# A change to a kernel

A Trainium2 kernel in raw Bass. Each change is traced through the code before it is run; then its result is given, and at the end why.

## The inputs

From the reference program:

~~~python
kernel_name = 'mk_metaformer_d2_conv_nhwc1024_r4_06e03b'
~~~

The reference program's inputs, by name, type and shape:

~~~text
x: float32 [16, 16, 16, 256]
L0_conv_t: float32 [16]
L0_conv_weights1: float32 [16, 16, 16, 2]
L0_conv_ke_weights: float32 [4, 8, 32]
L0_conv_ke_bias: float32 [1, 1, 32]
L0_ffn_router_w: float32 [8, 256]
L0_ffn_gate_w: float32 [8, 512, 256]
L0_ffn_up_w: float32 [8, 512, 256]
L0_ffn_down_w: float32 [8, 256, 512]
L1_conv_entry_w: float32 [3, 3, 256, 128]
L1_conv_entry_s: float32 [128]
L1_conv_entry_b: float32 [128]
L1_conv_vqk_w: float32 [128, 16]
L1_conv_vqk_s: float32 [16]
L1_conv_vqk_b: float32 [16]
L1_conv_hqk_w: float32 [128, 16]
L1_conv_hqk_s: float32 [16]
L1_conv_hqk_b: float32 [16]
L1_conv_val_w: float32 [128, 128]
L1_conv_val_s: float32 [128]
L1_conv_val_b: float32 [128]
L1_conv_vca_w0: float32 [128, 32]
L1_conv_vca_wh: float32 [4, 32, 32]
L1_conv_vca_we: float32 [32, 128]
L1_conv_hca_w0: float32 [128, 32]
L1_conv_hca_wh: float32 [4, 32, 32]
L1_conv_hca_we: float32 [32, 128]
L1_conv_end_w: float32 [128, 128]
L1_conv_end_s: float32 [128]
L1_conv_end_b: float32 [128]
L1_conv_il_w: float32 [256, 128]
L1_conv_il_s: float32 [128]
L1_conv_il_b: float32 [128]
L1_ffn_w_router: float32 [8, 256]
L1_ffn_w1_stack: float32 [8, 256, 256]
L1_ffn_w2_stack: float32 [8, 256, 256]
L1_ffn_ws1: float32 [512, 256]
L1_ffn_ws2: float32 [256, 512]
~~~

## The kernel

This version passes the check below. Parts that the changes do not touch are left out, as marked.

~~~python
from contextlib import ExitStack
import numpy as np
import concourse.bass as bass
from concourse import mybir
ALU = mybir.AluOpType
ACT = mybir.ActivationFunctionType
AX_X = mybir.AxisListType.X
F32 = mybir.dt.float32
I32 = mybir.dt.int32
HALF = mybir.dt.float32r
P = 128
IMAGES, ROWS, COLS, C = 16, 16, 16, 256
TOKENS = IMAGES * ROWS * COLS
TILES = TOKENS // P
KC = C // P
HALVES = TILES // IMAGES
ROWS_T = ROWS // HALVES
MODES = 16
E = 8
ROUTE_M = 32
I0, I1, IS = 512, 256, 512
SPLIT_K = 2
F = 128
# ... lines 24 to 31 left out
CHUNKS, CHUNK_T = 4, 8
RING = 2
# ... lines 34 to 36 left out
def constants():
# ... lines 38 to 46 left out
    parts["ident"] = np.eye(P)
# ... lines 48 to 58 left out
    parts["freq"] = np.pad(freq[:, None], ((0, P - 2 * MODES), (0, 0)))
    parts["phase"] = np.pad(np.where(j >= MODES, np.pi / 2, 0.0)[:, None], ((0, P - 2 * MODES), (0, 0)))
    head = (np.arange(COLS)[None, :] % 4 == j[:, None] // 8)
    parts["head"] = np.pad(head, ((0, P - 2 * MODES), (0, 0)))
    for name, group in (("same_col", np.arange(P) % 8), ("same_row", np.arange(P) // COLS)):
# ... lines 64 to 66 left out
        parts[name + "_l"] = np.pad(left, ((0, P - 9), (0, 0)))
        parts[name + "_r"] = np.pad(right, ((0, P - 9), (0, 0)))
    arrays, where = {}, {}
    for name, a in parts.items():
        a = np.asarray(a, np.float32)
        kind = "konst_mix" if name in ("dft", "idft", "freq", "phase", "head", "row_of") else "konst_attn" if name[:5] == "same_" else "konst"
        at = sum(other.shape[1] for other in arrays.get(kind, []))
        where[name] = (kind, at, a.shape[1])
# ... lines 75 to 83 left out
def build(nc, A, out):
    _, where = constants()
    ctx = ExitStack()
    with ctx:
# ... lines 88 to 95 left out
        def sb(name, shape, dt=F32, on=ctx, side=None):
            return on.enter_context(nc.sbuf_tensor(name, shape, dt, side=side))
        def pb(name, width, on=ctx):
            return on.enter_context(nc.psum_tensor(name, [P, width], F32))
        konst = {}
        def place_tables(kind, on=ctx):
            konst[kind] = sb(f"{kind}_sb", [P, sum(w for k, _, w in where.values() if k == kind)], on=on)
        place_tables("konst")
        def K(name, parts=P):
            kind, at, w = where[name]
            return konst[kind][0:parts, at:at + w]
        x_life = ExitStack()
        x_res = sb("x_res", [P, TILES * C], on=x_life, side="right")
        x_dram = nc.dram_tensor("x_rows", (P, TILES * C), F32, kind="Internal").ap()
        h_dram = nc.dram_tensor("h_rows", (TOKENS, C), F32, kind="Internal").ap()
# ... lines 111 to 117 stand in the diff
        twice_mean = sb("twice_mean", [P, CHUNK_T])
        var_eps = sb("var_eps", [P, CHUNK_T])
        sqrt_v = sb("sqrt_v", [P, CHUNK_T])
# ... lines 121 to 123 left out
        choices = sb("choices", [P, HALVES * P])
        w_top = choices[:, 0:2 * TILES]
        pos_i = choices[:, 2 * TILES:4 * TILES].bitcast(I32)
        ids_i = choices[:, 4 * TILES:4 * TILES + TABLE_T].bitcast(I32)
        experts_i = sb("experts_i", [1, WORDS], I32)
        moe0, moe0_right = ExitStack(), ExitStack()
        with ExitStack() as raw:
            gate0_raw, up0_raw = (sb(f"{name}0_raw", [P, E * KC * I0], on=raw) for name in ("gate", "up"))
        gate0_low, up0_low = (sb(f"{name}0_low", [P, E * KC * I0], HALF, on=moe0) for name in ("gate", "up"))
        loads = {n: nc.alloc_semaphore(name=f"loaded_{n}") for n in ("konst_mix", "konst", *(f"x{c}" for c in range(CHUNKS)), *(f"xt{c}" for c in range(CHUNKS)), "spectral", "router0", "gate0_0", "gate0_1", "up0", "down0", "down0_plain", "router1", "conv", "attn")}
        def x_tile(j, width=C, n=1):
# ... lines 135 to 143 left out
        class Halves:
# ... lines 145 to 148 left out
            def share(self, n):
                left = len(self.pieces) - self.first
                each = -(-left // (IMAGES - 1))
# ... lines 152 to 160 left out
            def high(self, act, n):
# ... lines 162 to 165 left out
                nc.scalar.activation(self.pieces[n][1], self.whole(n), ACT.Copy).then_inc(self.high_done, 1)
            def low(self, dve, n):
                dve.wait_ge(self.high_done, n + 1)
                low_half(nc.vector, self.pieces[n][2], self.whole(n), self.pieces[n][1]).then_inc(self.low_done, 1)
# ... lines 170 to 175 stand in the diff
            def __init__(self, tag, on):
                self.work, *self.one_hot = [sb(f"{tag}_{n}", [P, TILES * E], on=on) for n in ("work", "one_hot0", "one_hot1")]
                self.top = [sb(f"{tag}_top{k}", [P, TILES], on=on) for k in range(2)]
                self.row = sb(f"{tag}_row", [P, TILES], on=on)
            def select(self, chain, n, logits):
                part = PARTS[n]
                tiles = slice(*part)
# ... lines 183 to 189 stand in the diff
                    chain(nc.vector.tensor_tensor(by_token(work, part), of, over_e(top[k]), ALU.is_equal))
                    chain(nc.vector.tensor_tensor(by_token(work, part), by_token(work, part), over_j(K("first_wins"), part), ALU.mult))
                    chain(nc.vector.reduce_max(row[:, tiles], by_token(work, part), AX_X))
                    chain(nc.vector.tensor_tensor(by_token(one_hot[k], part), by_token(work, part), over_e(row), ALU.is_equal))
                    if k == 0:
                        chain(nc.vector.scalar_tensor_tensor(out=by_token(masked, part), in0=by_token(one_hot[0], part), scalar=-BIG,
                                                             in1=logits, op0=ALU.mult, op1=ALU.add))
        def router_front(tag, choice, w_router, load, halves, logits_ps, first):
            with ExitStack() as on:
                s = {n: sem(f"{tag}_{n}") for n in ("var", "sqrt", "rstd", "xn_dve", "xn_act", "transposed", "copied", "routed", "logits_sb", "logits", "chain", "spilled")}
# ... lines 200 to 207 stand in the diff
                def _(sp):
                    rows = h_dram.rearrange("(j p) c -> p j c", p=P)
                    first(sp)
                    for n in range(IMAGES):
# ... lines 212 to 217 left out
                    sp.wait_ge(s["spilled"], IMAGES * 16)
                    for b in range(RING):
                        sp.wait_ge(s_stored[b], IMAGES // RING * 16)
                @block.scalar
                def _(act):
# ... lines 223 to 232 left out
                                             scale=rstds[:, t:t + 1]).then_inc(s["xn_act"], 1)
                    def copy(n):
                        act.wait_ge(s["transposed"], n + 1)
# ... lines 236 to 248 stand in the diff
                    for n in range(IMAGES):
# ... lines 250 to 261 stand in the diff
                        pe.wait_ge(s["xn_dve"], n + 1)
                        pe.wait_ge(s["xn_act"], n + 1)
                        if n >= RING:
                            pe.wait_ge(s["copied"], n - RING + 1)
                        for kc in range(KC):
                            for h in range(HALVES):
                                last = nc.tensor.transpose(bankT[n % RING][:, (kc * HALVES + h) * P:(kc * HALVES + h + 1) * P],
                                                           xn[n % RING][:, h * C + kc * P:h * C + (kc + 1) * P], K("ident"))
# ... lines 270 to 298 stand in the diff
                    st = stats[:, :].rearrange("p (t f) -> p t f", f=6)
                    def variances(c):
                        for t in range(CHUNK_T):
                            last = nc.vector.bn_stats(stats[:, 6 * t:6 * t + 6], x_tile(c * CHUNK_T + t))
# ... lines 303 to 311 left out
                    def deviations(c):
                        tiles = slice(c * CHUNK_T, (c + 1) * CHUNK_T)
# ... lines 314 to 318 left out
                        chain(nc.vector.tensor_tensor(rstds[:, tiles], rstd[:, :], newton[:, :], ALU.mult))
                        nc.vector.tensor_tensor(shift[:, tiles], twice_mean[:, :], rstds[:, tiles], ALU.mult).then_inc(s["rstd"], 1)
# ... lines 321 to 331 left out
                    for n in range(IMAGES):
                        if n + 1 < IMAGES and (n + 1) % 4:
# ... lines 334 to 336 left out
                        if n % 4 == 0 and n // 4 + 1 < CHUNKS:
                            variances(n // 4 + 1)
                        if n % 4 == 2 and n // 4 + 1 < CHUNKS:
# ... lines 340 to 347 stand in the diff
                s = {n: sem(f"{tag}_{n}") for n in ("tail_chain", "apart", "exp", "totals", "bases", "words", "packed", "filled")}
                s_equal, s_one_hot, s_spread = ([sem(f"{tag}_{n}{k}") for k in range(2)] for n in ("equal", "one_hot", "spread"))
                one_hot, top, row = choice.one_hot, choice.top, choice.row
                sums_ps = pb(f"{tag}_sums", 512, on=tail)
                ids_ps = pb(f"{tag}_ids", TABLE_T, on=tail)
                words_ps = pb(f"{tag}_words", 512, on=tail)
# ... lines 354 to 365 left out
                def tokens(t, at, width):
                    return t[:, at:at + BATCH].unsqueeze(2).broadcast_to([P, BATCH, width])
# ... lines 368 to 374 left out
                def _(act):
                    act.wait_ge(s["apart"], 1)
                    nc.scalar.activation(share[:, :], apart[:, :], ACT.Exp).then_inc(s["exp"], 1)
                    for n in range(TILES // BATCH):
                        for k in range(2):
                            act.wait_ge(s_equal[k], n + 1)
                            for i in range(BATCH):
                                part = at_tile[k][n % RING][:, i * TABLE_T:(i + 1) * TABLE_T]
                                last = nc.scalar.activation(part, part.bitcast(F32), ACT.Copy, scale=token[:, n * BATCH + i:n * BATCH + i + 1])
                            last.then_inc(s_one_hot[k], 1)
                @block.tensor
                def _(pe):
                    pe.wait_ge(s["totals"], 1)
                    totals = count[:, :].rearrange("p (e j) -> p e j", e=E)[:, :, TILES - 1]
                    nc.tensor.matmul(sums_ps[:, 0:E], K("before"), totals, start=True, stop=True)
                    nc.tensor.matmul(sums_ps[:, E:2 * E], K("ones"), totals, start=True, stop=True).then_inc(s["bases"], 1)
                    nc.tensor.matmul(ids_ps[:, :], K("ident"), zeros[:, :], start=True, stop=False)
# ... lines 392 to 398 left out
                    nc.tensor.matmul(ids_ps[:, :], K("ident"), zeros[:, :], start=False, stop=True).then_inc(s["filled"], 1)
                    pe.wait_ge(s["words"], 1)
                    nc.tensor.matmul(words_ps[0:1, 0:WORDS], etile[:, :], K("words"), start=True, stop=True).then_inc(s["packed"], 1)
                @block.vector
                def _(dve):
                    chain = Chain(dve, s["tail_chain"])
                    choice.select(chain, 1, logits)
                    nc.vector.memset(zeros[:, :], 0.0)
                    chain(nc.vector.tensor_tensor(by_token(chosen), by_token(one_hot[0]), by_token(one_hot[1]), ALU.add))
                    for e in range(E):
                        last = nc.vector.tensor_tensor_scan(count[:, e * TILES:(e + 1) * TILES], zeros[:, 0:TILES],
                                                            by_token(chosen)[:, :, e], 0.0, ALU.add, ALU.add)
                    last.then_inc(s["totals"], 1)
                    nc.vector.tensor_tensor(apart[:, :], top[1][:, :], top[0][:, :], ALU.subtract).then_inc(s["apart"], 1)
                    nc.vector.tensor_scalar(token[:, :], K("tile_base"), K("column"), None, ALU.add)
# ... lines 414 to 421 left out
                    chain(nc.vector.tensor_tensor(by_token(chosen), count[:, :].rearrange("p (e j) -> p j e", e=E),
                                                  over_j(offset[:, :]), ALU.add))
                    for k in range(2):
                        chain(nc.vector.tensor_tensor(one_hot[k][:, :], one_hot[k][:, :], chosen[:, :], ALU.mult))
                        chain(nc.vector.reduce_sum(pos[:, k * TILES:(k + 1) * TILES], by_token(one_hot[k]), AX_X))
# ... lines 427 to 431 left out
                    for n in range(TILES // BATCH):
                        for k in range(2):
# ... lines 434 to 436 left out
                            nc.vector.tensor_tensor(table(at_tile[k][n % RING]), K("ramp")[:, 0:TABLE_T].unsqueeze(1).broadcast_to([P, BATCH, TABLE_T]),
                                                    tokens(slot_tile, at_j, TABLE_T), ALU.is_equal)
                            nc.vector.tensor_tensor(table(at_row[k][n % RING]), K("ramp").unsqueeze(1).broadcast_to([P, BATCH, P]),
# ... lines 440 to 445 left out
                    chain(nc.vector.tensor_scalar(past[:, :], ends[:, :], K("column"), None, ALU.is_le))
# ... lines 447 to 452 left out
        def mlp(tag, n_tiles, hidden, up, down, gate=None, load=(), experts=True, sink=None, plain=None, follow=None):
            KI = hidden // P
            DEPTH = ROUND_T
            on = ExitStack()
            with on:
# ... lines 458 to 463 left out
                def operand(name, width, w):
                    dt = F32 if len(w) == 1 else HALF
                    return [[sb(f"{tag}_{name}{b}_{part}", [P, width], dt, on=on) for part in range(len(w))] for b in range(RING)]
                rows = [sb(f"{tag}_rows_sb{g}", [P, C], on=on) for g in range(DEPTH)]
                DEPTH_R = 2 * DEPTH
                routed = [sb(f"{tag}_routed_sb{g}", [P, C], on=on) for g in range(DEPTH_R)] if not experts else None
# ... lines 470 to 474 left out
                bankH = pb(f"{tag}_bankH", 512, on=on)
                bankA = pb(f"{tag}_bankA", 512, on=on)
                bankG = [pb(f"{tag}_bankG{b}", 512, on=on) for b in range(RING)]
                bankU = [pb(f"{tag}_bankU{b}", 512, on=on) for b in range(RING)] if gate is not None else bankG
                bankY = [pb(f"{tag}_bankY{b}", 512, on=on) for b in range(RING)]
# ... lines 480 to 488 left out
                def _(pool):
# ... lines 490 to 495 left out
                    else:
                        for j in range(n_tiles):
                            for k in range(2):
# ... lines 499 to 501 left out
                                nc.gpsimd.indirect_dma_start(
                                    routed[u % DEPTH_R][:, :], None, y_dram,
# ... lines 504 to 541 left out
                def _(pe):
# ... lines 543 to 547 left out
                    def turn_h(t, i):
                        pe.wait_ge(s_rows[i % DEPTH], (t - i) * (16 // DEPTH) + (i // DEPTH + 1) * 16)
                        pe.wait_ge(s["h_copied"], t + 1)
                        for kc in range(KC):
                            last = nc.tensor.transpose(bankH[:, kc * P:(kc + 1) * P], rows[i % DEPTH][:, kc * P:(kc + 1) * P], K("ident"))
                        last.then_inc(s["h_turned"], 1)
                    def turn_a(t, i):
                        pe.wait_ge(s["a"], t + 1 + RING)
                        pe.wait_ge(s["a_copied"], t + 1)
                        for k in range(KI):
                            last = nc.tensor.transpose(bankA[:, k * P:(k + 1) * P], a_sb[i % RING][:, k * P:(k + 1) * P], K("ident"))
# ... lines 559 to 608 left out
                def _(act):
                    act.sem_inc(s["h_copied"], 1)
                    act.sem_inc(s["y_copied"], RING)
                    def copy_h(t, i):
                        act.wait_ge(s["h_turned"], t + 1)
                        act.wait_ge(s["up"], t + 1)
                        nc.scalar.activation(hT[i % RING][0][:, :], bankH[:, 0:C], ACT.Copy) \
# ... lines 616 to 624 left out
                    def copy_a(t, i):
# ... lines 626 to 629 left out
                        nc.scalar.activation(aT[i % RING][0][:, :], bankA[:, 0:KS * P], ACT.Copy).then_inc(s["a_high"], 1)
                    def copy_y(t, i):
                        act.wait_ge(s["down"], t + 1 + RING)
                        act.wait_ge(s_stored[i % RING], (t - i) * (16 // RING) + i // RING * 16 + 16)
                        nc.scalar.activation(y_sb[i % RING][:, :], bankY[i % RING][:, 0:C], ACT.Copy).then_inc(s["y_copied"], 1)
# ... lines 635 to 707 left out
        class SharedLead:
            GROUP = 4
            GROUPS = TILES // GROUP
            KI = IS // P
            N = GROUP * P
# ... lines 713 to 720 left out
            def load(self, sp, g):
# ... lines 722 to 725 left out
                width = KC * self.N
                sp.dma_start(self.hT_raw[g % RING][:, :], ht_dram[:, g * width:(g + 1) * width]).then_inc(self.s_raw[g % RING], 16)
            def high_h(self, act, g):
# ... lines 729 to 733 left out
                nc.scalar.activation(self.hT[g % RING][0][:, :], self.hT_raw[g % RING][:, :], ACT.Copy).then_inc(self.s["h_high"], 1)
# ... lines 735 to 750 left out
        def shared(lead, ws2):
            GROUP, GROUPS, KI, N = lead.GROUP, lead.GROUPS, lead.KI, lead.N
            LEAD = KI + 2
            DEPTH = 8
            AHEAD_Y = DEPTH // 2
            with ExitStack() as on:
                s = dict(lead.s, **{n: sem(f"shared_{n}") for n in ("square", "a_high", "a_low", "down", "sum", "added", "stored")})
                s_routed = [sem(f"shared_routed{g}") for g in range(DEPTH)]
                routed = [sb(f"shared_y{g}", [P, C], on=on) for g in range(DEPTH)]
# ... lines 760 to 786 left out
                def _(pe):
                    def project_back(t):
# ... lines 789 to 792 left out
                        for k in range(KI):
                            at = k * N + t % GROUP * P
# ... lines 795 to 803 left out
                def _(act):
                    def activate(c):
# ... lines 806 to 815 left out
                        nc.scalar.activation(aT[g % RING][0][:, k * N:(k + 1) * N], a[k][:, :], ACT.Copy).then_inc(s["a_high"], 1)
# ... lines 817 to 856 left out
        def attention(on):
            PAIRS = IMAGES // 2
            PT = 2 * HALVES
            BATCH = IMAGES // 2
            GATE = 5
            W2 = COLS + 2
            IMG = (ROWS + 2) * W2
# ... lines 864 to 870 left out
            s.update({f"f_{n}": sem(f"moe1_{n}") for n in ("var", "log", "root", "xn", "turned", "copied", "logits", "logits_t", "turned_back", "kept")})
# ... lines 872 to 893 left out
            xT = sb("moe1_xT", [P, KC * 512], on=on)
            logits_t = sb("moe1_logits_t", [P, P], on=on)
# ... lines 896 to 956 left out
            def image(part, kc, n):
                at = (n // 2 % RING * KC + kc) * 2 * IMG + n % 2 * IMG
# ... lines 959 to 964 left out
            def _(sp):
# ... lines 966 to 976 left out
                for i in range(0, PAIRS + DRAIN):
# ... lines 978 to 991 left out
                    if has(i - 5):
                        width = KC * 512
                        sp.wait_ge(s["f_copied"], 2 * (i - 5) + 2)
                        sp.dma_start(ht_dram[:, (i - 5) * width:(i - 4) * width], xT[:, :]).then_inc(s_turned_out, 16)
# ... lines 996 to 1000 left out
                for b in range(RING):
                    sp.wait_ge(s_stored[b], IMAGES // RING * 16)
# ... lines 1003 to 1014 left out
            def _(pe):
                def turn(p, n):
# ... lines 1017 to 1023 left out
                    for kc in range(KC):
                        for h in range(HALVES):
                            at = (n * HALVES + h) * C + kc * P
                            last = nc.tensor.transpose(bankT[:, (kc * HALVES + h) * P:(kc * HALVES + h + 1) * P], xn_p[:, at:at + P], K("ident"))
                    last.then_inc(s["turned"], 1)
                def convolve(p, first, end):
# ... lines 1030 to 1036 left out
                    for step in range(first, end):
# ... lines 1038 to 1041 left out
                        at = ((dr * 3 + dc) * KC + kc) * F
# ... lines 1043 to 1081 left out
                        last = nc.tensor.transpose(bankP[ax][:, t * P:(t + 1) * P], expo[ax][:, t * P:(t + 1) * P], K("ident"))
# ... lines 1083 to 1121 left out
                        last = nc.tensor.transpose(bankX[:, t * P:(t + 1) * P], gated[:, t * P:(t + 1) * P], K("ident"))
# ... lines 1123 to 1131 left out
                def branch(i):
# ... lines 1133 to 1139 left out
                    for kc in range(KC):
                        at = kc * IMAGES + b * BATCH
                        last = nc.tensor.matmul(dst, pooled[:, at:at + BATCH], il_w[:, kc * F:(kc + 1) * F], start=False, stop=(kc == KC - 1))
                    last.then_inc(s["branch"], 1)
                def turn_rows(p, n):
# ... lines 1145 to 1148 left out
                    pe.wait_ge(s["lows"], min(2 * (p + 5) + 2, IMAGES))
# ... lines 1150 to 1168 left out
                def turn_logits(p):
                    if not has(p):
                        return
                    pe.wait_ge(s["f_logits_t"], p + 1)
                    nc.tensor.transpose(bankX[:, 0:P], logits_t[:, :], K("ident")).then_inc(s["f_turned_back"], 1)
# ... lines 1174 to 1226 left out
            def _(act):
                def normalise(p, tiles=WHOLE):
                    if not has(p):
                        return
                    act.wait_ge(s["rstd"], batch(p, tiles) + 1)
# ... lines 1232 to 1237 left out
                def roots(p, f, tiles=WHOLE):
                    cols = slice(tiles[0], tiles[-1] + 1)
                    if has(p):
                        act.wait_ge(s["var"], batch(p, tiles) + 1)
# ... lines 1242 to 1245 left out
                    if has(p):
                        act.wait_ge(s["log"], batch(p, tiles) + 1)
# ... lines 1248 to 1271 left out
                def copy_rows(p, n):
# ... lines 1273 to 1278 left out
                    nc.scalar.activation(xT[:, :].rearrange("p (k x) -> p k x", k=KC)[:, :, n * 256:(n + 1) * 256],
                                         bankT[:, :].rearrange("p (k x) -> p k x", k=KC), ACT.Copy).then_inc(s["f_copied"], 1)
                def copy_logits(p):
                    if not has(p):
                        return
                    act.wait_ge(s["f_logits"], p + 1)
                    nc.scalar.activation(logits_t[:, :], bankX[:, 0:P], ACT.Copy).then_inc(s["f_logits_t"], 1)
# ... lines 1286 to 1317 left out
                def copy_along(p):
# ... lines 1319 to 1323 left out
                    nc.scalar.activation(att_along[p % RING][:, :], bankP["along"][:, :], ACT.Copy).then_inc(s["along_sb"], 1)
                def copy_gated(p):
# ... lines 1326 to 1328 left out
                    nc.scalar.activation(val2[:, :], bankX[:, :], ACT.Copy).then_inc(s["gated_sb"], 1)
                def copy_feat2(p):
# ... lines 1331 to 1335 left out
                    nc.scalar.activation(feat2[:, :], bankX[:, :], ACT.Copy).then_inc(s["feat2"], 1)
                nc.scalar.preload_act_table_set("natural_log_exp_and_others")
                act.wait_ge(loads["conv"], 16)
                for n in range(W_PARTS):
                    nc.scalar.activation(w_half[0][:, w_part(n)], w_raw[:, w_part(n)], ACT.Copy).then_inc(s["w_high"], 1)
# ... lines 1341 to 1347 left out
                for i in range(0, PAIRS + DRAIN):
# ... lines 1349 to 1360 left out
                    copy_logits(i - 5)
# ... lines 1362 to 1372 left out
            def _(dve):
                chain = Chain(dve, s["chain"])
                def add_routed(p, k, tiles):
# ... lines 1376 to 1379 left out
                    for t in tiles:
# ... lines 1381 to 1386 left out
                def statistics(p, tiles=WHOLE):
                    if not has(p):
                        return
                    cols = slice(tiles[0], tiles[-1] + 1)
                    dve.wait_ge(s["sum"], place(p, 1, tiles[-1]) + 1)
                    for t in tiles:
# ... lines 1393 to 1403 left out
                def deviations(p, tiles=WHOLE):
                    if not has(p):
                        return
                    cols = slice(tiles[0], tiles[-1] + 1)
                    if p:
                        dve.wait_ge(s["xn"], p + 1)
                    dve.wait_ge(s["root"], batch(p, tiles) + 1)
# ... lines 1411 to 1555 left out
                def keep_logits(p):
# ... lines 1557 to 1559 left out
                    last = nc.vector.tensor_copy(logits1[:, p * PT * E:(p + 1) * PT * E].rearrange("p (t e) -> p t e", e=E),
                                                 bankX[:, 0:P].rearrange("p (t m) -> p t m", m=ROUTE_M)[:, :, 0:E])
                    last.then_inc(s["f_kept"], 1)
                def tables():
                    dve.wait_ge(loads["attn"], ATTN_LOADS * 16)
                    for ax in AXES:
                        for side in range(2):
                            last = nc.vector.tensor_copy(mask[ax][side][:, :], K(f"{table[ax]}_{'lr'[side]}", 9))
# ... lines 1568 to 1573 left out
                    nc.vector.tensor_copy(ones2[:, :], K("ones", 2))
                    chain(nc.vector.tensor_copy(bias_part[0][:, :], bias_raw[:, :]))
                    chain(low_half(nc.vector, bias_part[1][:, :], bias_raw[:, :], bias_part[0][:, :]))
                    chain(nc.vector.tensor_scalar(bias_raw[:, :], bias_part[0][:, :].bitcast(F32), K("ident", 2)[:, 0:1], None, ALU.mult))
                    nc.vector.scalar_tensor_tensor(out=bias_rows[:, :], in0=bias_part[1][:, :].bitcast(F32), scalar=K("ident", 2)[:, 1:2], in1=bias_raw[:, :],
# ... lines 1579 to 1613 left out
                JOINS = {(4, 0): (0,), (4, 1): (1, 2), (5, 1): (3,), (8, 0): (4,), (8, 1): (5,), (9, 1): (6, 7)}
                for i in range(0, PAIRS + DRAIN):
                    sum_rows(i - 2)
# ... lines 1617 to 1623 stand in the diff
                        join(p)
                    row_stats(i - 4, 0)
                    add_routed(i + 2, 0, range(PT // 2, PT))
# ... lines 1627 to 1663 left out
        with ExitStack() as on:
            HALF_T = TILES // 2
            HALF_B = IMAGES // 2
# ... lines 1667 to 1672 left out
            with ExitStack() as held:
                xT = sb("mix_xT", [P, KC * TOKENS], on=held)
# ... lines 1675 to 1697 left out
            gate0_high, up0_high = (sb(f"{name}0_high", [P, E * KC * I0], HALF, on=moe0) for name in ("gate", "up"))
            step = 1024
            weight_pieces = [((loads[where], 16), high[:, at:at + step], low[:, at:at + step], raw_w[:, at:at + step])
                             for name, high, low, raw_w in (("gate0", gate0_high, gate0_low, gate0_raw), ("up0", up0_high, up0_low, up0_raw))
                             for at in range(0, E * KC * I0, step)
                             for where in ([f"gate0_{at // (E * KC * I0 // 2)}"] if name == "gate0" else ["up0"])]
            halves0 = Halves("w0", weight_pieces, first=GATE_PIECES)
            bankT = [pb(f"mix_bankT{b}", 512, on=on) for b in range(RING)]
            spec_ps = pb("mix_spec", TILES * 2 * MODES, on=on)
            mix_ps = pb("mix_mix", MODES * 2 * TILES, on=on)
            small_ps = pb("mix_small", 512, on=on)
# ... lines 1709 to 1716 left out
            def _(sp):
                sp.dma_start(spectral[:, :], A["spectral"]).then_inc(loads["spectral"], 16)
                tokens = TOKENS // CHUNKS
                for c in range(CHUNKS):
                    sp.dma_start(xT[:, :].rearrange("p (k t) -> p k t", k=KC)[:, :, c * tokens:(c + 1) * tokens],
                                 A["xt"].rearrange("p (k t) -> p k t", k=KC)[:, :, c * tokens:(c + 1) * tokens]).then_inc(loads[f"xt{c}"], 16)
                    sp.dma_start(x_tile(c * CHUNK_T, n=CHUNK_T), A["x"][:, c * CHUNK_T * C:(c + 1) * CHUNK_T * C]).then_inc(loads[f"x{c}"], 16)
                sp.dma_start(router0[:, :], A["L0_ffn_router_w"]).then_inc(loads["router0"], 16)
# ... lines 1725 to 1730 left out
            def _(act):
                for kind in ("konst_mix", "konst"):
                    act.dma_start(konst[kind][:, :], A[kind]).then_inc(loads[kind], 16)
                def block_diagonal(r, w3, rows=range(ROWS_T)):
                    for t in rows:
                        last = nc.scalar.activation(bd[r][:, :].rearrange("p (m t o) -> p m t o", t=ROWS_T, o=COLS)[:, :, t, :], w3, ACT.Copy,
                                                    scale=K("row_of")[:, t:t + 1])
                    if rows[-1] == ROWS_T - 1:
                        last.then_inc(s["block_diag"], 1)
                def copy_columns(o):
# ... lines 1741 to 1743 left out
                    nc.scalar.activation(columns[o % RING][:, :], bankT[o % RING][0:2 * MODES, :], ACT.Copy).then_inc(s["columns"], 1)
# ... lines 1745 to 1776 left out
                for g in range(2):
                    act.wait_ge(s["turned"], g + 1)
                    nc.scalar.activation(turned[0][:, g * 512:(g + 1) * 512], bankT[g][:, :], ACT.Copy).then_inc(s["turned_high"], 1)
            @block.vector
            def _(dve):
# ... lines 1782 to 1784 left out
                so5 = spec[:, :].rearrange("p (m v b h) -> p v b h m", v=3, b=IMAGES, h=HALVES)
# ... lines 1786 to 1788 left out
                def gather_stats(c):
                    dve.wait_ge(loads[f"x{c}"], 16)
                    for t in range(CHUNK_T):
                        at = 6 * (c % 2 * CHUNK_T + t)
                        last = nc.vector.bn_stats(stats_h[:, at:at + 6], x_tile(c * CHUNK_T + t))
                    return last
                def variances(half, last):
                    tiles = slice(half * HALF_T, (half + 1) * HALF_T)
# ... lines 1797 to 1800 left out
                    nc.vector.tensor_scalar(means[:, tiles], twice_h[:, :], 0.5, None, ALU.mult)
# ... lines 1802 to 1805 left out
                def deviations(half):
                    tiles = slice(half * HALF_T, (half + 1) * HALF_T)
# ... lines 1808 to 1812 left out
                    chain(nc.vector.tensor_tensor(rstds[:, tiles], rstd_h[:, :], newton_h[:, :], ALU.mult))
                def normalise(half):
                    tiles = slice(half * HALF_T, (half + 1) * HALF_T)
                    dve.wait_ge(s["dft"], (half + 1) * (BLOCKS // 2))
                    nc.vector.scalar_tensor_tensor(out=dc_h[:, :], in0=means[:, tiles], scalar=-float(C), in1=ps_tile[:, tiles, 0],
                                                   op0=ALU.mult, op1=ALU.add)
                    chain(nc.vector.tensor_tensor(by_tile[:, tiles, :], ps_tile[:, tiles, :],
                                                  rstds[:, tiles].unsqueeze(2).broadcast_to([P, HALF_T, 2 * MODES]), ALU.mult))
                    chain(nc.vector.tensor_tensor(by_tile[:, tiles, 0], dc_h[:, :], rstds[:, tiles], ALU.mult))
                def spectrum(half, m0, m1):
# ... lines 1823 to 1828 left out
                    for n, (r, w) in enumerate(((0, 0), (1, 1), (0, 1), (1, 0))):
# ... lines 1830 to 1837 left out
                freq, phase = K("freq", 2 * MODES), K("phase", 2 * MODES)
# ... lines 1839 to 1856 left out
                nc.vector.tensor_tensor(emb_x[:, :].rearrange("j (t i) -> j t i", i=COLS),
                                        emb[:, :].unsqueeze(2).broadcast_to([2 * MODES, ROWS, COLS]),
                                        K("head", 2 * MODES).unsqueeze(1).broadcast_to([2 * MODES, ROWS, COLS]),
# ... lines 1860 to 1875 left out
                chain(nc.vector.tensor_copy(idft[0][:, :], K("idft")))
                low_half(nc.vector, idft[1][:, :], K("idft"), idft[0][:, :])
# ... lines 1878 to 1892 left out
                mp = mix_ps[:, :].rearrange("p (m r b h) -> p r b h m", r=2, b=IMAGES, h=HALVES)
                sc = scaled[:, :].rearrange("p (b h r m) -> p r b h m", h=HALVES, r=2, m=MODES)
                for g in range(2):
# ... lines 1896 to 1899 left out
                    for r in range(2):
                        nc.vector.tensor_tensor(sc[:, r, :, :, modes], mp[:, r, :, :, modes],
                                                rn[:, :, modes].unsqueeze(1).broadcast_to([P, IMAGES, HALVES, GROUP_M]),
# ... lines 1903 to 1907 left out
                for n in range(IMAGES):
# ... lines 1909 to 1913 left out
            def _(pe):
                dft = K("dft").rearrange("p (k f) -> p k f", k=KC)
                def transform(o):
# ... lines 1917 to 1920 left out
                    for kc in range(KC):
                        last = nc.tensor.matmul(bankT[o % RING][0:2 * MODES, :], dft[:, kc, :], xT[:, kc * TOKENS + o * 512:kc * TOKENS + (o + 1) * 512],
                                                start=(kc == 0), stop=(kc == KC - 1))
                    last.then_inc(s["rows"], 1)
                def turn_columns(o):
                    pe.wait_ge(s["columns"], o + 1)
                    for t in range(4):
                        j = o * 4 + t
                        last = nc.tensor.transpose(spec_ps[:, j * 32:(j + 1) * 32], columns[o % RING][:, t * P:(t + 1) * P], K("ident", 2 * MODES)[:, 0:2 * MODES])
# ... lines 1930 to 1958 left out
                for g in range(8):
                    last = nc.tensor.transpose(bankT[g // 4][:, g % 4 * P:(g % 4 + 1) * P], scaled[:, g * P:(g + 1) * P],
                                               K("ident"))
                    if g % 4 == 3:
                        last.then_inc(s["turned"], 1)
                for n in range(IMAGES):
# ... lines 1965 to 1974 left out
        down0_high = sb("down0_high", [P, E * SPLIT_K * C], HALF, on=moe0)
        with ExitStack() as raw:
            down0_raw = sb("down0_raw", [P, E * SPLIT_K * C], on=raw)
        down0_low = sb("down0_low", [P, E * SPLIT_K * C], HALF, on=moe0)
# ... lines 1979 to 1986 left out
        def load_plain(sp):
            for k in range(SPLIT_K, I0 // P):
                sp.dma_start(down0_plain[k - SPLIT_K][:, :].rearrange("p (e c) -> p e c", e=E), by_expert[:, :, k, :]).then_inc(loads["down0_plain"], 16)
        weight_pieces.extend(((loads["down0"], 16), down0_high[:, at:at + step], down0_low[:, at:at + step], down0_raw[:, at:at + step])
# ... lines 1991 to 2000 stand in the diff
        moe0.close()
        clear_semaphores()
        x_res = sb("x_res1", [P, TILES * C], side="right")
# ... lines 2004 to 2013 left out
        router1 = sb("router1_sb", [P, KC * ROUTE_M])
# ... lines 2015 to 2023 left out
        routing = ExitStack()
        choice = Choice("moe1", routing)
        logits1 = sb("moe1_logits", [P, TILES * E], on=routing)
        def halves_of(name, width):
            return [sb(f"{name}_{n}", [P, width], HALF, side="right") for n in range(2)]
        up1 = halves_of("up1", E * KC * I1)
        down1, ws1, ws2 = [], [], []
        with ExitStack() as on:
# ... lines 2032 to 2038 stand in the diff
            shared(lead, ws2)
def padded_pair(v, h, axis):
    pad = [(0, 0), (0, 0)]
    pad[axis] = (0, 32 - G)
    return np.ascontiguousarray(np.concatenate([np.pad(v, pad), np.pad(h, pad)], axis))
def block_diagonal(v, h):
    return np.ascontiguousarray(np.concatenate([np.concatenate([v, np.zeros_like(v)], 1), np.concatenate([np.zeros_like(h), h], 1)], 0))
def by_contracted_row(w):
    e, o, c = w.shape
    return np.ascontiguousarray(w.reshape(e, o, c // P, P).transpose(3, 0, 2, 1).reshape(P, -1))
def layouts(inputs):
    a = {k: np.asarray(v) for k, v in inputs.items()}
    t = np.ascontiguousarray
    return {
# ... lines 2053 to 2069 left out
        "out_rows": t(np.concatenate([a[f"L1_conv_{n}"] for n in ("end_s", "il_s", "val_s", "end_b", "il_b", "val_b")])[None]),
        "L1_ffn_w_router": by_contracted_row(np.pad(a["L1_ffn_w_router"], ((0, ROUTE_M - E), (0, 0)))[None]),
        "L1_ffn_ws1": by_contracted_row(a["L1_ffn_ws1"][None]),
# ... lines 2073 to 2079 stand in the diff
    }
def kernel(**inputs):
    import concourse.bacc as bacc
# ... lines 2083 to 2089 left out
    return r.results[0]["out"].reshape(IMAGES, ROWS, COLS, C)
~~~

## The check

Each version is built for the chip and then run in the instruction-level simulator with its race detector on. The run must end, and the outputs must be finite and agree with the reference within bounds. A version can fail by a data race, a semaphore race, a deadlock, NaN or inf, wrong values, a read of memory that it has not written, or a refusal by the build. The simulator fills memory that was never written with NaN and refuses most reads of bytes that still belong to an earlier tile.

## Change 1, to the kernel above

~~~diff
--- before.py
+++ after.py
@@ -111,7 +111,7 @@
         branch_dram = nc.dram_tensor("branch_rows", (IMAGES, F), F32, kind="Internal").ap()
         ht_dram = nc.dram_tensor("h_turned", (P, KC * TOKENS), F32, kind="Internal").ap()
         y_dram = nc.dram_tensor("y_rows", (SLOT_TILES * P, C), F32, kind="Internal").ap()
-        router0 = sb("router0_sb", [P, KC * E])
+        router0 = sb("router0_sb", [P, KC * ROUTE_M])
         stats = sb("stats", [P, CHUNK_T * 6])
         means = sb("means", [P, TILES])
         rstds = sb("rstds", [P, TILES])
@@ -170,6 +170,8 @@
         PARTS = ((0, 3 * TILES // 4), (3 * TILES // 4, TILES))
         def by_token(t, part=(0, TILES)):
             return t[:, part[0] * E:part[1] * E].rearrange("p (j e) -> p j e", e=E)
+        def by_pair(t, part):
+            return t[:, part[0] * ROUTE_M:part[1] * ROUTE_M].rearrange("p (j m) -> p j m", m=ROUTE_M)[:, :, 0:E]
         def over_j(t, part=(0, TILES)):
             return t.unsqueeze(1).broadcast_to([P, part[1] - part[0], E])
         class Choice:
@@ -183,7 +185,6 @@
                 work, one_hot, masked, top, row = self.work, self.one_hot, self.one_hot[1], self.top, self.row
                 def over_e(t):
                     return t[:, tiles].unsqueeze(2).broadcast_to([P, part[1] - part[0], E])
-                logits = logits.rearrange("p (j e) -> p j e", e=E)
                 for k in range(2):
                     of = logits if k == 0 else by_token(masked, part)
                     chain(nc.vector.reduce_max(top[k][:, tiles], of, AX_X))
@@ -200,8 +201,8 @@
                 s_stored = [sem(f"{tag}_stored{b}") for b in range(RING)]
                 xT = [sb(f"{tag}_xT{b}", [P, KC * HALVES * P], on=on) for b in range(RING)]
                 bankT = [pb(f"{tag}_bankT{b}", 512, on=on) for b in range(RING)]
-                bankL = [pb(f"{tag}_bankL{b}", HALVES * P, on=on) for b in range(RING)]
-                logits_t = choices[0:E, :]
+                bankL = [pb(f"{tag}_bankL{b}", P, on=on) for b in range(RING)]
+                logits_t = [choices[:, b * P:(b + 1) * P] for b in range(RING)]
                 shift = sb(f"{tag}_shift", [P, TILES], on=on)
                 block = on.enter_context(nc.Block())
                 @block.sync
@@ -236,13 +237,11 @@
                         if n >= RING:
                             act.wait_ge(s["routed"], n - RING + 1)
                         nc.scalar.activation(xT[n % RING][:, :], bankT[n % RING][:, :], ACT.Copy).then_inc(s["copied"], 1)
-                    def copy_logits(n):
-                        if n < 0:
-                            return
-                        act.wait_ge(s["routed"], n + 1)
-                        if n:
-                            act.wait_ge(s["logits"], n)
-                        nc.scalar.activation(logits_t, bankL[n % RING][0:E, :], ACT.Copy).then_inc(s["logits_sb"], 1)
+                    def copy_logits(q):
+                        act.wait_ge(s["routed"], 2 * q + 2)
+                        if q >= RING:
+                            act.wait_ge(s["logits"], q - RING + 1)
+                        nc.scalar.activation(logits_t[q % RING], bankL[q % RING][:, :], ACT.Copy).then_inc(s["logits_sb"], 1)
                     root(0)
                     normalise(0)
                     normalise(1)
@@ -250,12 +249,13 @@
                         for piece in halves.share(n):
                             halves.high(act, piece)
                         copy(n)
-                        copy_logits(n - 1)
+                        if n % 2 == 0 and n:
+                            copy_logits(n // 2 - 1)
                         if n + RING < IMAGES:
                             normalise(n + RING)
                         if n % 4 == 1 and n // 4 + 1 < CHUNKS:
                             root(n // 4 + 1)
-                    copy_logits(IMAGES - 1)
+                    copy_logits(IMAGES // 2 - 1)
                 @block.tensor
                 def _(pe):
                     def transpose(n):
@@ -270,29 +270,27 @@
                         last.then_inc(s["transposed"], 1)
                     def route(n):
                         pe.wait_ge(s["copied"], n + 1)
-                        if n >= RING:
-                            pe.wait_ge(s["logits_sb"], n - RING + 1)
+                        q = n // 2
+                        if n % 2 == 0 and q >= RING:
+                            pe.wait_ge(s["logits_sb"], q - RING + 1)
                         for kc in range(KC):
-                            last = nc.tensor.matmul(bankL[n % RING][0:E, :], w_router[:, kc * E:(kc + 1) * E],
-                                                    xT[n % RING][:, kc * HALVES * P:(kc + 1) * HALVES * P], start=(kc == 0), stop=(kc == KC - 1))
+                            for h in range(HALVES):
+                                at = (n % 2 * HALVES + h) * ROUTE_M
+                                last = nc.tensor.matmul(bankL[q % RING][at:at + ROUTE_M, :], w_router[:, kc * ROUTE_M:(kc + 1) * ROUTE_M],
+                                                        xT[n % RING][:, (kc * HALVES + h) * P:(kc * HALVES + h + 1) * P], start=(kc == 0), stop=(kc == KC - 1))
                         last.then_inc(s["routed"], 1)
-                    def turn_logits(n):
-                        if n < 0:
-                            return
-                        pe.wait_ge(s["logits_sb"], n + 1)
-                        for h in range(HALVES):
-                            t = n * HALVES + h
-                            at = t % PARTS[0][1] * E
-                            last = nc.tensor.transpose(logits_ps[t // PARTS[0][1]][:, at:at + E], logits_t[:, h * P:(h + 1) * P], K("ident", E)[:, 0:E])
-                        last.then_inc(s["logits"], 1)
+                    def turn_logits(q):
+                        pe.wait_ge(s["logits_sb"], q + 1)
+                        nc.tensor.transpose(logits_ps[:, q * P:(q + 1) * P], logits_t[q % RING], K("ident")).then_inc(s["logits"], 1)
                     pe.wait_ge(loads[load], 16)
                     transpose(0)
                     for n in range(IMAGES):
                         if n + 1 < IMAGES:
                             transpose(n + 1)
                         route(n)
-                        turn_logits(n - 1)
-                    turn_logits(IMAGES - 1)
+                        if n % 2 == 1 and n > 1:
+                            turn_logits(n // 2 - 1)
+                    turn_logits(IMAGES // 2 - 1)
                 @block.vector
                 def _(dve):
                     chain = Chain(dve, s["chain"])
@@ -340,8 +338,8 @@
                             deviations(n // 4 + 1)
                         if n % 4 == 3 and n + 1 < IMAGES:
                             normalise(n + 1)
-                    dve.wait_ge(s["logits"], PARTS[0][1] // HALVES)
-                    choice.select(chain, 0, logits_ps[0][:, 0:PARTS[0][1] * E])
+                    dve.wait_ge(s["logits"], PARTS[0][1] // (2 * HALVES))
+                    choice.select(chain, 0, by_pair(logits_ps, PARTS[0]))
         def router_tail(tag, choice, logits, late=None):
             BATCH = 4
             with ExitStack() as tail:
@@ -1617,7 +1615,7 @@
                     sum_columns(i - 3)
                     add(i - 4)
                     if i == PAIRS + DRAIN - 1:
-                        choice.select(chain, 0, logits1[:, 0:PARTS[0][1] * E])
+                        choice.select(chain, 0, by_token(logits1, PARTS[0]))
                     add_routed(i + 2, 0, range(0, PT // 2))
                     leaky(i - 2, 0)
                     for p in JOINS.get((i, 0), ()):
@@ -1991,10 +1989,10 @@
                              for at in range(0, E * SPLIT_K * C, step))
         with ExitStack() as routing:
             choice = Choice("moe0", routing)
-            logits_ps = [pb(f"moe0_logits{n}", 512, on=routing) for n in range(2)]
+            logits_ps = pb("moe0_logits", TILES * ROUTE_M, on=routing)
             router_front("moe0", choice, router0, "router0", halves0, logits_ps, load_down)
             end_x_life()
-            router_tail("moe0", choice, logits_ps[1][:, 0:(TILES - PARTS[0][1]) * E], load_plain)
+            router_tail("moe0", choice, by_pair(logits_ps, PARTS[1]), load_plain)
         mlp("experts0", SLOT_TILES, I0, [up0_high, up0_low], [down0_high, down0_low], [gate0_high, gate0_low],
             (("down0_plain", (I0 // P - SPLIT_K) * 16),), plain=down0_plain)
         moe0_right.close()
@@ -2032,7 +2030,7 @@
             attention(on)
         clear_semaphores()
         with routing:
-            router_tail("moe1", choice, logits1[:, PARTS[1][0] * E:PARTS[1][1] * E])
+            router_tail("moe1", choice, by_token(logits1, PARTS[1]))
         with ExitStack() as held:
             lead = SharedLead(ws1, held)
             mlp("experts1", SLOT_TILES, I1, up1, down1, follow=lead)
@@ -2073,7 +2071,7 @@
         "L1_ffn_ws2": by_contracted_row(a["L1_ffn_ws2"][None]),
         "L1_ffn_w1_stack": by_contracted_row(a["L1_ffn_w1_stack"]),
         "L1_ffn_w2_stack": by_contracted_row(a["L1_ffn_w2_stack"]),
-        "L0_ffn_router_w": by_contracted_row(a["L0_ffn_router_w"][None]),
+        "L0_ffn_router_w": by_contracted_row(np.pad(a["L0_ffn_router_w"], ((0, ROUTE_M - E), (0, 0)))[None]),
         "L0_ffn_gate_w": by_contracted_row(a["L0_ffn_gate_w"]),
         "L0_ffn_up_w": by_contracted_row(a["L0_ffn_up_w"]),
         "L0_ffn_down_w": by_contracted_row(a["L0_ffn_down_w"]),
~~~

### Trace

1. Hunks in order.
 - `router0` widens from KC*E to KC*ROUTE_M = 64 columns.
 - `by_pair` is new: a view of 32-column groups that keeps the first 8 columns.
 - `select` no longer rearranges `logits`, so callers pass 3-D views.
 - `bankL` is now 128 columns wide, and `logits_t` becomes two [128,128] slices of `choices`.
 - `copy_logits(q)` on ACT works per pair of images, with new counts on `routed`, `logits` and `logits_sb`.
 - ACT calls it at even n > 0 and once at the end.
 - PE `route` writes four 32-partition blocks of `bankL[q % RING]`; `turn_logits(q)` is one 128x128 transpose into `logits_ps`.
 - DVE waits on `logits` for PARTS[0][1] // (2*HALVES).
 - moe1's `select` and `router_tail` callers pass `by_token`.
 - `logits_ps` becomes one PSUM tensor of TILES*ROUTE_M columns in place of two of 512.
 - The host pads `L0_ffn_router_w` to 32 rows.

2. Constants: TOKENS = 4096, TILES = 32, HALVES = 2, KC = 2, PARTS = ((0,24),(24,32)). There are 8 pairs, and pair q covers tiles 4q to 4q+3. The padded weight is [1,32,256], so `by_contracted_row` gives [128,64] with column kc*32 + e. `router0` is [128,64] and its DMA fills all of it; `w_router[:, kc*ROUTE_M:(kc+1)*ROUTE_M]` matches. SBUF grows by 192 bytes per partition.

3. Do the four accumulation groups in one bank damage each other? The order in `route` is kc0 h0 (start), kc0 h1 (start), kc1 h0, kc1 h1, and the outputs begin at partition 0 or 32 for even n, 64 or 96 for odd n. The Trainium skill's PSUM page says that a first matmul clears bits over the bank times the quadrants it writes, and that groups in different quadrants are independent. Each group owns one quadrant of 32 partitions. Different column tiles may also use one bank at a time. The four groups stay intact, and all 128 partitions are written before ACT reads them.

4. Can ACT read `bankL` while PE refills it? For q = 0, `copy_logits(0)` waits `routed` >= 2, after route(0) and route(1). Route(4), q = 2, waits `logits_sb` >= 1, which is copy 0. Route(5) follows on PE. Route(14), q = 7, waits `logits_sb` >= 6, which is copy 5 of the same buffer. That reuse is ordered. Whether two 512-byte `bankL` tensors share a bank depends on `psum_tensor` placement, which is not printed.

5. `logits_t[b]` lies in `choices`, which has 256 columns, so b = 0 and 1 fill it exactly. Copy q >= 2 waits `logits` >= q-1, which is turn q-2, the last reader of that slot. Turn q waits `logits_sb` >= q+1. Aliases `w_top`, `pos_i` and `ids_i` have no writer printed inside the front block.

6. Does the new schedule deadlock? ACT at n = 2 does copy(2), then copy_logits(0), needing route(1). PE reaches route(1) after transpose(2), whose xn_act comes from `normalise(2)` at ACT n = 0. PE at n = 3 does route(3), then turn(0), needing `logits_sb` 1 from ACT n = 2. A middle trip: ACT n = 8 does copy_logits(3), needing `routed` 8 and `logits` 2; turn(1) ran at PE n = 5. The last: PE n = 15 does turn(6), with `logits_sb` 7 from ACT n = 14; ACT's final copy_logits(7) needs `routed` 16 and `logits` 6, turn(5) at PE n = 13; then turn(7). No cycle appears, and `logits` ends at 8.

7. Layout after the transpose: pair q lands at columns q*128, with tile j = 4q + i at q*128 + 32i = 32j. `by_pair` slices from part[0]*32 with stride 32 and keeps 8. Part 0 is columns 0 to 767, part 1 columns 768 to 1023. Values match the reference tile order. DVE waits 24 // 4 = 6, so pairs 0 to 5 and tiles 0 to 23 have been written. In moe1, `by_token(logits1, PARTS[0])` and `by_token(logits1, PARTS[1])` are the same columns with the same split as before.

8. Do PE writes still share a bank with DVE reads? A bank is 512 fp32 columns, and `logits_ps` has 1024. A 128-column output must fit within one bank; assuming the bank-aligned placement that two whole banks imply, pairs 0 to 3 (tiles 0 to 15) sit in the first bank and pairs 4 to 7 (tiles 16 to 31) in the second. The select of part 0 reads tiles 0 to 23, so it reads columns 512 to 767 of the second bank. Turns 6 and 7 write columns 768 to 1023 of that same bank on all four quadrants. The old code put t // 24 in separate tensors, so part 0 had a 512-column bank of its own.

9. Is there an order between those two? DVE runs `dve.wait_ge(s["logits"], ...)` with 6 and then `reduce_max(top[k][:, tiles], of, AX_X)`. Six increments mean turn(5), issued at PE n = 13. Turn(6) follows route(15) and waits `logits_sb` >= 7; turn(7) waits `logits_sb` >= 8. Both counts come from ACT copies that wait on `routed` and `logits`, never on a DVE read of `logits_ps`. PE's waits on DVE are `xn_dve` in `transpose`, posted before the select. Nothing holds turns 6 and 7 until the select has read.

10. Could DVE instead happen to come later? Its last `normalise(15)` has to precede transpose(15), then copy(15) on ACT, route(15), turn(6), copy_logits(7), turn(7). After posting `xn_dve` 16, DVE has at most its remaining low-half pieces, partly left out, and those wait only on `high_done`, which ACT raises before its final copies. Then it enters the select, which reads `logits` in `reduce_max`, `is_equal` and the `scalar_tensor_tensor`. The two streams run in the same stretch of time. The Trainium skill's PSUM page states that PE writing and VectorE reading one bank and quadrant collide even at disjoint columns, and that hardware does not arbitrate.

11. Part 1 is read in the tail, after the front's block has ended, so only the part 0 read is exposed.

12. Weighing: layout, weight padding, quadrant groups, buffer reuse and schedule all hold. The open fault is the second bank of `logits_ps`, read by DVE for tiles 16 to 23 while PE writes tiles 24 to 31 with no semaphore between. The columns differ, so the values would come out right if only addresses counted, which leaves some room. The forecast is a PSUM bank conflict between PE and DVE.

Verdict before the run: it fails with a data race (chance of passing: 19 in 100).

### Result

The version failed with a data race.

~~~text
PsumBankConflict: PSUM bank conflict (core 0): PE WRITE(moe0_logits) and the earlier DVE READ(moe0_logits) both use PSUM bank 1, partitions 0-31, and nothing orders them: the earlier instruction is DVE instruction #251 and engine PE is only synchronized with DVE instructions through #249.
Prior Instruction I-1301 : DVE TensorTensor wait:S[moe0_chain]>=33 out=[dt.float32@moe0_work_set:[[256, 128], [1, 192]]] in=[dt.float32@moe0_logits_set:[[1024, 128], [32, 24], [1, 8]], dt.float32@moe0_top0_set:[[32, 128], [1, 24], [0, 8]]] op=AluOpType.is_equal  update:S[moe0_chain]++1
Current Instruction I-1089 :  PE Matmult wait:S[moe0_logits_sb]>=7 out=[dt.float32@moe0_logits_set+768:[[1024, 128], [1, 128]]] in=[dt.float32@konst_sb_set:[[562, 128], [1, 128]], dt.float32@choices_set:[[256, 128], [1, 128]]] start_tensor_calc=True stop_tensor_calc=True is_transpose=True tile_size=(128, 128) tile_position=(0, 0)  update:S[moe0_logits]++1
~~~

## Trying a fix

Steps 8 and 9 found this: I-1301 is select's `is_equal` reading `moe0_logits` tiles 0 to 23, and I-1089, waiting `moe0_logits_sb` >= 7, is `turn_logits(6)` writing at column 768, also bank 1. Part 1 needs its own bank; a longer DVE wait would instead postpone the early select.

~~~diff
--- before.py
+++ after.py
@@ -282,5 +282,7 @@
                     def turn_logits(q):
                         pe.wait_ge(s["logits_sb"], q + 1)
-                        nc.tensor.transpose(logits_ps[:, q * P:(q + 1) * P], logits_t[q % RING], K("ident")).then_inc(s["logits"], 1)
+                        pairs = PARTS[0][1] // (2 * HALVES)
+                        at = q % pairs * P
+                        nc.tensor.transpose(logits_ps[q // pairs][:, at:at + P], logits_t[q % RING], K("ident")).then_inc(s["logits"], 1)
                     pe.wait_ge(loads[load], 16)
                     transpose(0)
@@ -340,5 +342,5 @@
                             normalise(n + 1)
                     dve.wait_ge(s["logits"], PARTS[0][1] // (2 * HALVES))
-                    choice.select(chain, 0, by_pair(logits_ps, PARTS[0]))
+                    choice.select(chain, 0, by_pair(logits_ps[0], PARTS[0]))
         def router_tail(tag, choice, logits, late=None):
             BATCH = 4
@@ -1990,8 +1992,8 @@
         with ExitStack() as routing:
             choice = Choice("moe0", routing)
-            logits_ps = pb("moe0_logits", TILES * ROUTE_M, on=routing)
+            logits_ps = [pb(f"moe0_logits{n}", width, on=routing) for n, width in enumerate((1024, 512))]
             router_front("moe0", choice, router0, "router0", halves0, logits_ps, load_down)
             end_x_life()
-            router_tail("moe0", choice, by_pair(logits_ps, PARTS[1]), load_plain)
+            router_tail("moe0", choice, by_pair(logits_ps[1], (0, TILES - PARTS[0][1])), load_plain)
         mlp("experts0", SLOT_TILES, I0, [up0_high, up0_low], [down0_high, down0_low], [gate0_high, gate0_low],
             (("down0_plain", (I0 // P - SPLIT_K) * 16),), plain=down0_plain)
~~~

Pairs 0 to 5 fill 768 columns of the first tensor; pairs 6 and 7 fill 256 of the second. Widths of 1024 and 512 are whole banks, so turns 6 and 7 no longer touch a bank that the part 0 select reads. The front needs seven banks of eight if each `bankL` takes one. Left-out PSUM tensors in the tail, or a numerical fault the race hid, are the remaining risks, and both look small. Chance of passing: 90 in 100.

The patched version passed the check.

The pass bears out the separation: turns 6 and 7 now write a bank that the part 0 `select` does not read, though the patched version was not run on a chip. The patch cures the fault without a new wait and keeps the early select. It gives up one more PSUM bank while the moe0 routing lasts. Raising the DVE wait on `logits` to `IMAGES // 2` would be another place to mend, untested.

## Why change 1 failed

The rule is the Trainium skill's on PSUM: two engines must not use one bank and quadrant at once, even in disjoint columns. Before the change, `logits_ps[t // PARTS[0][1]]` kept the columns of part 1 in a tensor and bank of their own, so the early select needed no order against the last turns.

A chip would be exposed too: the skill measured an error and wrong data for overlapping accesses. This overlap was not run there.

The trace in hindsight. The forecast was right. Steps 8 and 9 decided it: the bank arithmetic, then the missing order between `logits` >= 6 and turns 6 and 7.

Step 8 is loose in "it reads columns 512 to 767": `by_pair` keeps 8 of each 32, so the last column read is 23*32+7 = 743. The bank shared is the same.

Step 8 assumed bank-aligned placement; the message's bank 1 supports it. Step 4 left `bankL` placement open. Nothing printed orders `route(2)`, which writes `bankL[1]`, against `copy_logits(0)`, which reads `bankL[0]`, so the pass of the patched version suggests two separate banks. Step 5, on aliases of `choices`, and step 10, on DVE's remaining work, rested on left-out lines. Step 11 rested on what the end of the front's `nc.Block()` orders, which the printed code does not show.

To carry over. When separate PSUM tensors are merged or their stride grows, recompute which bank each reader's and writer's columns fall in: a logical split that is no multiple of 512 fp32 columns can put one engine's read and another's write in one bank. Disjoint columns do not protect them there; if they also share a quadrant, they need an order between them or separate banks.
